# A change to a kernel

A Trainium2 kernel in raw Bass. Each change is traced through the code before it is run; then its result is given, and at the end why.

## The inputs

The reference program's inputs, by name, type and shape:

~~~text
x: float32 [6250, 256]
src: int32 [206250]
dst: int32 [206250]
edge_attr_64: float32 [206250, 64]
L0_gnn_u: float32 [64, 128]
L0_gnn_W1: float32 [448, 512]
L0_gnn_b1: float32 [512]
L0_gnn_W2: float32 [512, 256]
L0_gnn_b2: float32 [256]
L0_mix_wq: float32 [256, 256]
L0_mix_wk: float32 [256, 256]
L0_mix_wv: float32 [256, 256]
L0_mix_wo: float32 [256, 256]
L0_mix_bo: float32 [256]
L0_mix_ln_k_g: float32 [64]
L0_mix_ln_k_b: float32 [64]
L0_mix_ln_v_g: float32 [64]
L0_mix_ln_v_b: float32 [64]
L0_ffn_gamma: float32 [256]
L0_ffn_beta: float32 [256]
L0_ffn_Wr: float32 [256, 8]
L0_ffn_br: float32 [8]
L0_ffn_W1: float32 [8, 256, 512]
L0_ffn_b1: float32 [8, 512]
L0_ffn_W2: float32 [8, 512, 256]
L0_ffn_b2: float32 [8, 256]
~~~

## The kernel

This version passes the check below. Parts that the changes do not touch are left out, as marked.

~~~python
from contextlib import ExitStack, contextmanager
import concourse.bass as bass
from concourse import mybir
ALU = mybir.AluOpType
ACT = mybir.ActivationFunctionType
AX_X = mybir.AxisListType.X
F32 = mybir.dt.float32
BF16 = mybir.dt.bfloat16
I32 = mybir.dt.int32
U32 = mybir.dt.uint32
N = 6250
D = 256
EA = 64
HID = 512
HEADS, HD = 4, 64
NE = 8
EPS = 1e-5
P = 125
NT = N // P
KC = D // 128
HC = HID // 128
E = 206250
EC = E // P
SEGS = 10
SC = EC // SEGS
STEPS = 5
SLOTS = 3
CH = SC // (STEPS * SLOTS)
NB = 25
BN = N // NB
UR = 256
GROUPS = 11
NU = 2 * GROUPS * STEPS
assert (SC * P + NB * (UR - 1)) // UR <= NU
SEG_ROWS = NU * UR
ROW = EA + 2
AGG = 2 * (EA + 1)
RING = 4
LAG = RING - 2
assert GROUPS % RING == RING - 1
BEHIND = STEPS + 1
CREDIT = GROUPS
STEP_OFF = -(-2 * GROUPS // 4) * 4
PREFIX_STEP = 2
PREFIX = 1
OH = 256
FILLS = 30
K = 2
TR = 128
ET = (N * K + NE * (TR - 1)) // TR + 1
ET += ET % 2
MOVE = 5
BIG = 3.0e38
class Steps:
    def __init__(self, eng, sem):
        self.eng, self.sem, self.base, self.k = eng, sem, 0, 0
    def did(self, ins):
        ins.then_inc(self.sem, 1)
        self.k += 1
    def wait(self):
        self.eng.wait_ge(self.sem, self.base + self.k)
    @contextmanager
    def loop(self, start, end, per):
        with self.eng.Fori(start, end) as i:
            base, k = self.base, self.k
            self.base, self.k = base + k + (i - start) * per, 0
            yield i
            assert self.k == per, (self.k, per)
            self.base, self.k = base, k + (end - start) * per
def build(nc, x, src, edge_attr, gnn_u, gnn_W1, gnn_b1, gnn_W2, gnn_b2,
          wq, wk, wv, wo, bo, k_g, k_b, v_g, v_b, gamma, beta, Wr, br, W1, b1, W2, b2,
          out, buckets, x1, sorted_y, expert_out):
    with ExitStack() as ctx:
        def sb(name, shape, dt=F32):
            return ctx.enter_context(nc.sbuf_tensor(name, shape, dt))
        def psum(name, shape, dt=F32):
            return ctx.enter_context(nc.psum_tensor(name, shape, dt))
        def sem(name):
            return ctx.enter_context(nc.semaphore(name))
        x_or_xnT = sb("x_or_xnT", [128, NT * D])
        xs = x_or_xnT[0:P, :].rearrange("p (j d) -> p j d", d=D)
# ... lines 82 to 85 left out
        def carver(store, at=0):
            at = [at]
            return lambda shape, dt=F32: carve(store, at, shape, dt)
# ... lines 89 to 131 left out
        zeros = sb("zeros", [128, SEG_ROWS * ROW // 128 // FILLS])
# ... lines 133 to 160 left out
        stats = sb("stats", [P, NT, 6])
        mv = sb("mv", [P, NT, 2])
        sd = sb("sd", [P, NT])
        rstd = sb("rstd", [P, NT])
# ... lines 165 to 227 left out
        s_x = sem("s_x")
# ... lines 229 to 245 left out
        s_stats = sem("s_stats")
# ... lines 247 to 294 left out
        s_x1 = sem("s_x1")
        s_sortfill = sem("s_sortfill")
        s_b1 = sem("s_b1")
        s_chist = sem("s_chist")
# ... lines 299 to 323 left out
        ZW = SEG_ROWS * ROW // 128 // FILLS
        SFILLS = 64
        SW = ET * D // SFILLS
        assert SW * SFILLS == ET * D and SW <= ZW
        NCONST = 13
        block = ctx.enter_context(nc.Block())
        def wait_apart(eng, sem, value):
            if not isinstance(value, int):
                value = eng.to_reg(value)
            eng.wait_ge(s_const, NCONST)
            eng.wait_ge(sem, value)
        def after(eng, sem, value):
            if not (isinstance(value, int) and value <= 0):
                eng.wait_ge(sem, value)
        def in_turn(eng, step, loop=None):
            for b in range(2):
                step(b, b, 0)
            with (loop or eng.Fori)(1, NB // 2 - 1) as i:
                for a in range(2):
                    step(2 * i + a, a, i)
            for b in range(NB // 2 * 2 - 2, NB):
                step(b, b % 2, b // 2)
        def known_below(b, n):
            return isinstance(b, int) and b < n
        def known_from(b, n):
            return isinstance(b, int) and b >= n
        def experts_of(kind):
            def load(i):
                _, e = nc.values_load_multi_w_load_instructions(
                    experts3[0:1, bass.ds(i, 1), :].rearrange("p i e -> p (i e)"), engines=(kind,), min_val=0,
                    max_val=NE - 1, skip_runtime_bounds_check_because="they are cut off at NE - 1")
                return e
            return load
        def pairwise(eng, step, last, load=lambda i: (None,) * 4):
            e = load(0)
            for a in range(2):
                step(a, a, 0, e[a:])
            with eng.Fori(1, last // 2) as i:
                e = load(i)
                for a in range(2):
                    step(2 * i + a, a, i, e[a:])
        @block.sync
        def _(sp):
            def load_chunk(k, col):
                src_cols = ea_v[:, bass.ds(col * EA, CH * EA)]
                dst = stage[:, k].rearrange("p c f -> p (c f)")
                sp.dma_start(dst[0:112, :], src_cols[0:112, :]).then_inc(s_stage[k], 16)
                sp.dma_start(dst[112:P, :], src_cols[112:P, :]).then_inc(s_stage[k], 16)
            def prefill(s):
                if not isinstance(s, int) or s > 0:
                    sp.wait_ge(s_prefill, s * (FILLS * 16))
                for q in range(FILLS):
                    sp.dma_start(buck_fill[bass.ds(s, 1), :, q * ZW:(q + 1) * ZW].rearrange("s p q -> (s p) q"),
                                 zeros[:, :]).then_inc(s_prefill, 16)
            def load_unit(g, k):
                sp.wait_ge(s_group, g + 1)
                sp.dma_start(unit[:, k].rearrange("p (u j) f -> p u (j f)", u=2),
                             buck_units[bass.ds(g, 1)].rearrange("g p u q -> (g p) u q")).then_inc(s_unit[k], 16)
            sp.dma_start(pos[:, :], src.rearrange("(p t) -> p t", p=P)).then_inc(s_src, 16)
            for k in range(SLOTS):
                load_chunk(k, k * CH)
            sp.wait_ge(s_const, 1)
            prefill(0)
            for a in range(5):
                sp.dma_start(xs[:, 10 * a:10 * a + 10, :],
                             x.rearrange("(t p) d -> p t d", p=P)[:, 10 * a:10 * a + 10, :]).then_inc(s_x, 16)
            def load(dst, src_ap):
                sp.dma_start(dst, src_ap).then_inc(s_w, 16)
            for n, w in enumerate((wk, wv, wo)):
                load(raw[:, n], w.rearrange("(c p) i -> p c i", p=128))
# ... lines 394 to 402 left out
            for n, row in enumerate((k_g, k_b)):
                load(k_rows[:, n, :], row.rearrange("(a d) -> a d", a=1).to_broadcast([128, HD]))
            for n, row in enumerate((k_g, k_b, v_g, v_b)):
                for h in range(2):
                    load(kv_cols[h * HD:(h + 1) * HD, n:n + 1], row.rearrange("(p a) -> p a", a=1))
            x_tiles = x.rearrange("(j p) d -> j p d", p=P)
            x1_tiles = x1.rearrange("(j p) d -> j p d", p=P)
            def load_g(dst, src_ap):
                sp.dma_start(dst, src_ap).then_inc(s_gw, 16)
# ... lines 412 to 415 left out
            def step(s, i, units, last=False, mix2=False):
                j = (s - SEGS // 2) * (2 * STEPS) + i * 2
                if mix2:
                    for a in range(2):
                        sp.wait_ge(s_x1, (j + 1) * 16)
                        sp.dma_start(xt[:, a, :], x_tiles[bass.ds(j + a, 1)].rearrange("a p d -> (a p) d"))\
                            .then_inc(s_xt2[a], 16)
                if units:
                    for k in range(GROUPS):
                        load_unit((s * STEPS + i - BEHIND) * GROUPS + k, k)
                if not last:
                    for k in range(SLOTS):
                        sp.wait_ge(s_copied, s * (STEPS * SLOTS) + i * SLOTS + k + 1)
                        load_chunk(k, s * SC + (i * SLOTS + SLOTS + k) * CH)
                if mix2:
                    for a in range(2):
                        sp.wait_ge(s_mixed, j + a + 2)
                        sp.dma_start(x1_tiles[bass.ds(j + a, 1)].rearrange("a p d -> (a p) d"), xt[:, a, :])\
                            .then_inc(s_x1, 16)
            def scattered(s):
                for k in range(SLOTS):
                    value = (s + 1) * (STEPS * CH * 16)
                    if isinstance(s, int):
                        sp.wait_ge(s_scat[k], value)
                    else:
                        wait_apart(sp, s_scat[k], value)
            prefill(1)
            with sp.Fori(0, STEPS) as i:
                step(0, i, False)
            for first, end in ((1, 2), (2, SEGS // 2), (SEGS // 2, SEGS - 1)):
                with sp.Fori(first, end) as s:
                    prefill(s + 1)
                    step(s, 0, first > 1, mix2=first >= SEGS // 2)
                    scattered(s - 1)
                    with sp.Fori(1, STEPS) as i:
                        step(s, i, True, mix2=first >= SEGS // 2)
            sp.dma_start(sorted_y.rearrange("(p q) d -> p (q d)", p=128).rearrange("p (q w) -> p q w", w=SW),
                         zeros[:, 0:SW].unsqueeze(1).to_broadcast([128, SFILLS, SW])).then_inc(s_sortfill, 16)
            step(SEGS - 1, 0, True, mix2=True)
            scattered(SEGS - 2)
            with sp.Fori(1, STEPS - 1) as i:
                step(SEGS - 1, i, True, mix2=True)
            step(SEGS - 1, STEPS - 1, True, last=True, mix2=True)
            step(SEGS, 0, True, last=True)
            scattered(SEGS - 1)
            with sp.Fori(1, BEHIND) as i:
                step(SEGS, i, True, last=True)
            sp.wait_ge(s_x1, (NT + 1) * 16)
            x1_pairs = x1.rearrange("(b t p) d -> b p t d", p=P, t=2)
            def load_x1(b, a):
                sp.dma_start(x1t[:, a], x1_pairs[bass.ds(b, 1)].rearrange("b p t d -> (b p) t d")).then_inc(s_x1in[a], 16)
            def store_x1(b, a):
                sp.wait_ge(s_x1done, b + 1)
                sp.dma_start(x1_pairs[bass.ds(b, 1)].rearrange("b p t d -> (b p) t d"), x1t[:, a]).then_inc(s_x1out, 16)
                sp.wait_ge(s_x1out, (b + 1) * 16)
                wait_apart(sp, s_yn, b + 1)
# ... lines 472 to 477 left out
            for c in range(HC):
                sp.dma_start(W2_all.rearrange("p (e c d) -> p e c d", c=HC, d=D)[:, :, c, :],
                             W2.rearrange("e (c p) d -> p e c d", p=128)[:, :, c, :]).then_inc(s_we, 16)
            sp.dma_start(b2_rows, b2.rearrange("(a e) d -> a (e d)", a=1).to_broadcast([128, NE * D])).then_inc(s_we, 16)
            with sp.Fori(0, NB // 2 - 1) as i:
                for a in range(2):
# ... lines 484 to 490 left out
            sp.wait_ge(s_lgc, NB)
            sp.dma_start(b1_rows, b1.rearrange("(a e) h -> a (e h)", a=1).to_broadcast([128, NE * HID])).then_inc(s_b1, 16)
            for m in range(MOVE):
                sp.wait_ge(s_sent[m], NT // MOVE * K * 16)
            row_tiles = sorted_y.rearrange("(r p) d -> r p d", p=TR)
            out_tiles = expert_out.rearrange("(r p) d -> r p d", p=TR)
            def load_rows(r, a):
                sp.dma_start(row_in[:, a, :], row_tiles[bass.ds(r, 1)].rearrange("a p d -> (a p) d"))\
                    .then_inc(s_rowin[a], 16)
            def store_rows(r, a):
                sp.wait_ge(s_eyb, r + 1)
                sp.dma_start(out_tiles[bass.ds(r, 1)].rearrange("a p d -> (a p) d"), y_out[:, a, :])\
                    .then_inc(s_eout[a], 16)
            def expert_rows(r, a, i, e):
                sp.wait_ge(s_zt, r + 1)
                load_rows(r + 2, a)
                store_rows(r, a)
# ... lines 508 to 512 left out
            def combine(i):
                for m in range(MOVE):
                    after(sp, s_final[m], i * 16)
                    sp.dma_start(res[:, m, :], x1_tiles[bass.ds(i * MOVE + m, 1)].rearrange("a p d -> (a p) d"))\
                        .then_inc(s_res[m], 16)
                for m in range(MOVE):
                    sp.wait_ge(s_comb, i * MOVE + m + 1)
                    sp.dma_start(out_nodes[bass.ds(i * MOVE + m, 1)].rearrange("a p d -> (a p) d"), res[:, m, :])\
                        .then_inc(s_final[m], 16)
# ... lines 522 to 528 left out
        def _(pool):
            pool.memset(zeros[:, :], 0.0).then_inc(s_const, 1)
            for k, (free, n) in enumerate([(s_x1, 16), (s_mixed, 1), (s_ss, 1), (s_mix, 1), (s_xt, 1), (s_kvacc, 1),
                                           (s_added, RING - 1 - LAG)]):
# ... lines 533 to 548 left out
                      allow_small_or_imprecise_dtypes=True).then_inc(s_const, 1)
            pool.iota(rk_i[:, 0:SEGS], [[SEG_ROWS // 128, SEGS]], base=0, channel_multiplier=0).then_inc(s_cst2, 1)
            pool.wait_ge(s_cst2, 3)
            pool.affine_select(out=ident[:, :], in_=ident[:, :], compare_op=ALU.not_equal, fill=1.0,
                               base=0, pattern=[[-1, 128]], channel_multiplier=1).then_inc(s_const, 1)
            pool.affine_select(out=below[:, :], in_=below[:, :], compare_op=ALU.is_ge, fill=1.0,
                               base=0, pattern=[[-1, P]], channel_multiplier=1).then_inc(s_const, 1)
            pool.tensor_scalar(seg_start[:, :], rk_i[:, 0:SEGS], 128.0, 0.0, ALU.mult, ALU.add).then_inc(s_const, 1)
            with pool.Fori(0, SEGS) as s:
                wait_apart(pool, s_prefill, (s + 1) * (FILLS * 16))
                with pool.Fori(0, STEPS) as i:
                    for k in range(SLOTS):
                        c = s * (STEPS * SLOTS) + i * SLOTS + k
                        pool.wait_ge(s_copied, c + 1)
                        wait_apart(pool, s_meta, (c + 1) * 2)
                        for e in range(CH):
                            pool.indirect_dma_start(buckets[:, :], bass.IndirectOffsetOnAxis(rows_at[:, k, e:e + 1], 0),
                                                    rows[:, k, e, :], None).then_inc(s_scat[k], 16)
            pool.wait_ge(s_sortfill, 16)
            def dispatch(i):
                for m in range(MOVE):
                    wait_apart(pool, s_staged, (i * MOVE + m + 1) * 2)
                    for k in range(K):
                        pool.indirect_dma_start(sorted_y[:, :], bass.IndirectOffsetOnAxis(send_at[:, m, k:k + 1], 0),
                                                send[:, m, :], None).then_inc(s_sent[m], 16)
            with pool.Fori(0, NT // MOVE) as i:
                dispatch(i)
            for a in range(2):
                pool.wait_ge(s_eout[a], ET // 2 * 16)
            def fetch(i):
                for m in range(MOVE):
                    if not isinstance(i, int):
                        wait_apart(pool, s_comb, (i - 1) * MOVE + m + 1)
                    wait_apart(pool, s_cat, i * MOVE + m + 1)
                    for k in range(K):
                        pool.indirect_dma_start(fetched[:, m, k, :], None, expert_out[:, :],
                                                bass.IndirectOffsetOnAxis(send_at[:, m, k:k + 1], 0)).then_inc(s_fetch[m], 16)
            fetch(0)
# ... lines 587 to 589 left out
        def _(act):
            did = Steps(act, s_act)
            act.wait_ge(s_const, NCONST)
            def chunk(s, i, k):
                c = s * (STEPS * SLOTS) + i * SLOTS + k
                n = s * STEPS + i
                act.wait_ge(s_stage[k], (n + 1) * 32)
                after(act, s_scat[k], n * (CH * 16))
                nc.scalar.copy(rows[:, k, :, 0:EA], stage[:, k, :, :]).then_inc(s_copied, 1)
                col = s * SC + (i * SLOTS + k) * CH
                nc.scalar.copy(rows[:, k, :, EA + 1:ROW],
                               local[:, bass.ds(col, CH)].rearrange("p (c a) -> p c a", a=1)).then_inc(s_meta, 1)
                nc.scalar.copy(rows_at[:, k, :], pos[:, bass.ds(col, CH)]).then_inc(s_meta, 1)
            def pass1(j, a):
                act.wait_ge(s_xt, j + 2)
                pt = ps_t[:, 0:KC * P].rearrange("p (c n) -> p c n", c=KC)
                nc.scalar.copy(xnT_t[:, a], pt).then_inc(s_xtc, 1)
                nc.scalar.copy(xnT[:, bass.ds(j, 1)].rearrange("p a c n -> p (a c) n"), pt).then_inc(s_xtc, 1)
                act.wait_ge(s_kvp, j + 1)
                act.wait_ge(s_ss, j + 1)
                nc.scalar.activation(sq[:, :], ps_kv[0:P, :], ACT.Square).then_inc(s_sq, 1)
                act.wait_ge(s_ss, j + 2)
                nc.scalar.activation(hsd[:, :], ss[:, :], ACT.Sqrt, bias=eps_col[:, :], scale=1.0 / HD).then_inc(s_hsd, 1)
            def pass2(j, a):
                act.wait_ge(s_mix, j + 1)
                nc.scalar.copy(xnT_t[:, a], xnT[:, bass.ds(j, 1)].rearrange("p a c n -> p (a c) n")).then_inc(s_x2, 1)
            def step(s, i, mix, rank_first=False):
                for k in range(SLOTS):
                    chunk(s, i, k)
                for a in range(2):
                    if mix == 1:
                        pass1(s * (2 * STEPS) + i * 2 + a, a)
                    else:
                        pass2((s - SEGS // 2) * (2 * STEPS) + i * 2 + a, a)
            act.wait_ge(s_rank, 1)
            for k in range(SLOTS):
                chunk(0, 0, k)
            for n in range(3):
                act.wait_ge(s_wT, n + 1)
                dst = (w_kv[:, :, 0:D], w_kv[:, :, D:2 * D], w_oT[:, :, :])[n]
                nc.scalar.copy(dst, ps_t[:, :].rearrange("p (c d) -> p c d", c=KC)).then_inc(s_wTc, 1)
            act.wait_ge(s_stats, 1)
            nc.scalar.activation(sd[:, :], mv[:, :, 1], ACT.Sqrt, bias=eps_col[:, :]).then_inc(s_sd, 1)
            act.wait_ge(s_hb, 1)
            nc.scalar.activation(h_bias[:, :], ps_kv[:, 0:HC], ACT.Copy).then_inc(s_hbc, 1)
            for a in range(2):
                pass1(a, a)
            with act.Fori(1, STEPS) as i:
                step(0, i, 1)
            with act.Fori(1, SEGS // 2) as s:
                act.wait_ge(s_rank, s + 1)
                with act.Fori(0, STEPS) as i:
                    step(s, i, 1)
            for c in range(KC):
                act.wait_ge(s_kvo, KC)
                nc.scalar.copy(kvo[:, c, :], ps_t[:, c * D:(c + 1) * D]).then_inc(s_kvoc, 1)
            for c in range(KC):
                act.wait_ge(s_mixw, KC)
                nc.scalar.copy(mix_w[:, c, :], ps_kv[:, c * D:(c + 1) * D]).then_inc(s_mixwc, 1)
            with act.Fori(SEGS // 2, SEGS) as s:
                act.wait_ge(s_rank, s + 1)
                with act.Fori(0, STEPS) as i:
                    step(s, i, 2)
            act.wait_ge(s_gb, 1)
            nc.scalar.copy(gb_col[:, :, :], ps_t[:, 0:2 * KC].rearrange("p (n c) -> p n c", n=2)).then_inc(s_gbc, 1)
            def keep_agg(b):
                act.wait_ge(s_aggt, b + 1)
                nc.scalar.copy(aggT[:, :, :], ps_rank[0:EA, 0:2 * P].rearrange("p (t n) -> p t n", t=2)).then_inc(s_aggtc, 1)
            def relu(b, a):
                after(act, s_o, b - 1)
                for hc in range(HC):
                    if hc % 2 == 0:
                        act.wait_ge(s_h, b * 2 + hc // 2 + 1)
                    nc.scalar.activation(hT[:, a, hc].rearrange("p t n -> p (t n)"),
                                         ps_acc[hc // 2][:, (hc % 2) * BN:(hc % 2 + 1) * BN], ACT.Relu,
                                         bias=h_bias[:, hc:hc + 1]).then_inc(s_relu, 1)
            def keep_y(b, a):
                act.wait_ge(s_yn, b + 1)
                nc.scalar.copy(xs[:, bass.ds(b * 2, 2), :], y2[:, a]).then_inc(s_keep, 1)
                after(act, s_lg, b)
                act.wait_ge(s_yt, b + 1)
                for c in range(KC):
                    nc.scalar.activation(ynT[:, c].rearrange("p t n -> p (t n)"), ps_t[:, c * BN:(c + 1) * BN],
                                         ACT.Identity, scale=gb_col[:, 0, c:c + 1],
                                         bias=gb_col[:, 1, c:c + 1]).then_inc(s_ytc, 1)
            def keep_logits(b):
                act.wait_ge(s_lg, b + 1)
                nc.scalar.copy(logits[:, bass.ds(b * 2, 2), :],
                               ps_kv[0:P, 0:2 * NE].rearrange("p (t e) -> p t e", t=2)).then_inc(s_lgc, 1)
            def bucket(b, a, i):
                if not known_from(b, NB - 1):
                    relu(b + 1, 1 - a)
                if not known_below(b, 2):
                    keep_logits(b - 2)
                if not known_from(b, NB - 2):
                    keep_agg(b + 2)
                if not known_below(b, 1):
                    keep_y(b - 1, 1 - a)
                act.wait_ge(s_mv2, b + 1)
                nc.scalar.activation(sd2[:, :], mv2[:, :, 1], ACT.Sqrt, bias=eps2_col[:, :], scale=1.0 + EPS).then_inc(s_sd2, 1)
# ... lines 690 to 698 left out
            def stage_rows(i):
                for m in range(MOVE):
                    after(act, s_sent[m], i * (K * 16))
                    t = i * MOVE + m
                    nc.scalar.copy(send[:, m, :], xs[:, bass.ds(t, 1), :].rearrange("p a d -> p (a d)")).then_inc(s_staged, 1)
                    nc.scalar.copy(send_at[:, m, :], place[:, :, bass.ds(t, 1)].rearrange("p k a -> p (k a)")).then_inc(s_staged, 1)
# ... lines 705 to 708 left out
            def scale_rows(r, a):
                act.wait_ge(s_zt, r + 1)
                after(act, s_eh, r - 1)
                for c in range(KC):
                    nc.scalar.activation(zT[:, a, c, :], ps_t[:, c * TR:(c + 1) * TR], ACT.Identity,
                                         scale=gb_col[:, 0, c:c + 1], bias=gb_col[:, 1, c:c + 1]).then_inc(s_ztc, 1)
            def gelu(r, a):
                act.wait_ge(s_ehb, r + 1)
                after(act, s_gt, r - 1)
                nc.scalar.activation(hg[:, a, :], hb[:, a, :], ACT.Gelu).then_inc(s_gelu, 1)
            def expert_tile(r, a, i, e):
                gelu(r + 1, 1 - a)
                scale_rows(r + 2, a)
# ... lines 722 to 728 left out
            def place_back(i):
                for m in range(MOVE):
                    after(act, s_fetch[m], i * (K * 16))
                    nc.scalar.copy(send_at[:, m, :],
                                   place[:, :, bass.ds(i * MOVE + m, 1)].rearrange("p k a -> p (k a)")).then_inc(s_cat, 1)
# ... lines 734 to 737 left out
        def _(dve):
            did = Steps(dve, s_dve)
            v = nc.vector
            def rank_stages(s):
# ... lines 742 to 773 left out
                did.did(v.tensor_copy(hist[:, 0:1], up_to[:, 0:1]))
                v.tensor_tensor(hist[:, 1:], up_to[:, 1:], up_to[:, 0:NB - 1], ALU.subtract).then_inc(s_hist, 1)
                yield PREFIX
                dve.wait_ge(s_prefix, s + 1)
# ... lines 778 to 821 left out
                v.tensor_scalar(agg_off[:, bass.ds(s * (STEPS * STEP_OFF), STEPS * STEP_OFF)]
                                .rearrange("p (i u) -> p i u", i=STEPS)[:, :, late:2 * GROUPS],
                                started[:, :, 0:2 * GROUPS - late], float(AGG), None, ALU.mult).then_inc(s_rank, 1)
                if isinstance(s, int):
                    dve.wait_ge(s_rank, s + 1)
                else:
                    wait_apart(dve, s_rank, s + 1)
            def rank(s):
                for _ in rank_stages(s):
                    pass
            RANK = 25
            def pair(n, k, offs):
# ... lines 834 to 837 left out
                for t in range(3):
                    v.tensor_scalar(onehot[:, k % RING, t, :], node_iota[:, :], unit[:, k, t, EA + 1:ROW], None,
                                    ALU.is_equal)
                add_unit(g - LAG, (k - LAG) % GROUPS, 0, offs[2 * k])
                v.tensor_scalar(onehot[:, k % RING, 3, :], node_iota[:, :], unit[:, k, 3, EA + 1:ROW], None,
                                ALU.is_equal)
                did.wait()
                v.tensor_tensor(rest_lo[:, k % RING], rest[:, k % RING], rest_hi[:, k % RING], ALU.subtract)\
                    .then_inc(s_onehot, 1)
                add_unit(g - LAG, (k - LAG) % GROUPS, 1, offs[2 * k + 1])
            aggf = agg[:, :, :].rearrange("p b f -> p (b f)")
            def slots_of(n):
                _, offs = nc.values_load_multi_w_load_instructions(
                    agg_off[0:1, bass.ds(n * STEP_OFF, STEP_OFF)], engines=(mybir.EngineType.DVE,),
                    min_val=0, max_val=NB * AGG, skip_runtime_bounds_check_because="rank() writes only slots' offsets")
                return offs
            def add_unit(g, k, u, off):
                if u == 0:
                    dve.wait_ge(s_group, g + CREDIT + 1)
                    dve.wait_ge(s_added, g + RING - 1)
                slot = aggf[:, bass.ds(off, AGG)]
                add = v.tensor_tensor(slot, slot, ps_g[k % RING][0:P, u * AGG:(u + 1) * AGG], ALU.add)
                if u == 0:
                    did.did(add)
                else:
                    add.then_inc(s_added, 1)
            def mix_stages(j, a):
                def normalise():
                    dve.wait_ge(s_xt, j + 1)
                    v.tensor_scalar(xn[:, a], xs[:, bass.ds(j, 1), :].rearrange("p a d -> p (a d)"),
                                    mv[:, bass.ds(j, 1), 0], rstd[:, bass.ds(j, 1)],
                                    ALU.subtract, ALU.mult).then_inc(s_xn, 1)
                def squares():
                    dve.wait_ge(s_sq, j + 1)
                    v.tensor_reduce(ss[:, :], sq[:, :].rearrange("p (h d) -> p h d", d=HD), AX_X, ALU.add)\
                        .then_inc(s_ss, 1)
                def kv():
                    dve.wait_ge(s_hsd, j + 1)
                    did.did(v.reciprocal(hrs[:, :], hsd[:, :]))
                    did.wait()
                    dve.wait_ge(s_kvacc, j + 1)
                    dst = kvn[:, a].rearrange("p (h d) -> p h d", d=HD)
                    v.tensor_tensor(dst, ps_kv[0:P, :].rearrange("p (h d) -> p h d", d=HD),
                                    hrs[:, :].unsqueeze(2).to_broadcast([P, 8, HD]), ALU.mult).then_inc(s_kvn, 1)
                return {0: normalise, 3: squares, 4: kv}
            def mix2(j, a, n):
                dve.wait_ge(s_mix, j + 2)
                dve.wait_ge(s_xt2[a], (n + 1) * 16)
                v.tensor_tensor(xt[:, a], xt[:, a], ps_kv[0:P, a * D:(a + 1) * D], ALU.add).then_inc(s_mixed, 1)
            def step(s, i, mix, groups, ranking=None):
                if mix == 1:
                    j = s * (2 * STEPS) + i * 2
                    todo = mix_stages(j, 0)
                    todo.update({k + 5: f for k, f in mix_stages(j + 1, 1).items()})
                elif mix == 2:
                    j = (s - SEGS // 2) * (2 * STEPS) + i * 2
                    n2 = (s - SEGS // 2) * STEPS + i
                    todo = {2: lambda: mix2(j, 0, n2), 7: lambda: mix2(j + 1, 1, n2)}
                else:
                    todo = {}
                n = s * STEPS + i - BEHIND
                for k in range(GROUPS):
                    if groups:
                        if k == 0:
                            offs = slots_of(n)
                        pair(n, k, offs)
                    if k in todo:
                        todo[k]()
                    if ranking is not None:
                        ranking(i)
            def segment(s, mix, groups):
                stages = rank_stages(s + 1)
                at_prefix = []
                def ranking(i):
                    if at_prefix and i < PREFIX_STEP:
                        return
                    if next(stages, None) is PREFIX:
                        at_prefix.append(True)
                for i in range(STEPS):
                    step(s, i, mix, groups and not (isinstance(s, int) and s * STEPS + i < BEHIND), ranking)
                    if i == PREFIX_STEP - 1:
                        assert at_prefix
                assert next(stages, PREFIX + 1) == PREFIX + 1
            G_STEP = 2 * GROUPS
            M_STEP = 2
            did.did(v.memset(agg_off[:, :], NB * AGG))
            did.did(v.memset(agg[:, 0:1, :], 0.0))
            v.memset(agg[:, 1:, :], 0.0).then_inc(s_group, CREDIT)
            for k in range(GROUPS - LAG, GROUPS):
                did.did(v.memset(ps_g[k % RING][:, :], 0.0))
            dve.wait_ge(s_const, NCONST)
            dve.wait_ge(s_src, 16)
            rank(0)
            dve.wait_ge(s_wTc, 2)
            for c in range(KC):
                wc = w_kv[:, c].rearrange("p (h d) -> p h d", d=HD)
                did.did(v.tensor_reduce(csum[:, c], wc, AX_X, ALU.add))
            did.wait()
            did.did(v.tensor_scalar(csum[:, :, :], csum[:, :, :], 1.0 / HD, None, ALU.mult))
            did.wait()
            for c in range(KC):
                wc = w_kv[:, c].rearrange("p (h d) -> p h d", d=HD)
                last = v.tensor_tensor(wc, wc, csum[:, c].unsqueeze(2).to_broadcast([128, 8, HD]), ALU.subtract)
                last.then_inc(s_wkv, 1)
            dve.wait_ge(s_x, 80)
            with did.loop(0, NT, 1) as j:
                did.did(v.bn_stats(stats[:, bass.ds(j, 1), :].rearrange("p a d -> p (a d)"),
                                   xs[:, bass.ds(j, 1), :].rearrange("p a d -> p (a d)")))
            did.wait()
            did.did(v.tensor_tensor(mv[:, :, 0], stats[:, :, 1], stats[:, :, 4], ALU.add))
            did.did(v.tensor_tensor(mv[:, :, 1], stats[:, :, 1], stats[:, :, 4], ALU.subtract))
            did.did(v.tensor_tensor(rstd[:, :], stats[:, :, 2], stats[:, :, 5], ALU.add))
            did.wait()
            did.did(v.tensor_scalar(mv[:, :, 0], mv[:, :, 0], 0.5, None, ALU.mult))
            did.did(v.tensor_tensor(sd[:, :], mv[:, :, 1], mv[:, :, 1], ALU.mult))
            did.wait()
            did.did(v.tensor_scalar(sd[:, :], sd[:, :], 0.25, None, ALU.mult))
            did.wait()
            v.scalar_tensor_tensor(mv[:, :, 1], rstd[:, :], 1.0 / D, sd[:, :], ALU.mult, ALU.add).then_inc(s_stats, 1)
            dve.wait_ge(s_sd, 1)
            did.did(v.reciprocal(rstd[:, :], sd[:, :]))
            did.wait()
            segment(0, 1, False)
            segment(1, 1, True)
            with did.loop(2, SEGS // 2, RANK + STEPS * (M_STEP + G_STEP)) as s:
                segment(s, 1, True)
            dve.wait_ge(s_kvacc, NT + 1)
            did.did(v.memset(kv_sb[:, :, :], 0.0))
            did.wait()
            did.did(v.tensor_copy(kv_sums[:, :], ps_sums))
            did.did(v.tensor_scalar(k_shift[:, KC:], kv_cols[:, 1:2], float(N), None, ALU.mult))
            did.wait()
            for c in range(KC):
                did.did(v.scalar_tensor_tensor(k_shift[:, c:c + 1], kv_sums[:, c:c + 1], kv_cols[:, 0:1],
                                               k_shift[:, KC:], ALU.mult, ALU.add))
            did.wait()
            v.tensor_copy(kvo[:, 0, :].rearrange("p (c n) -> p c n", c=KC),
                          k_shift[:, 0:KC].unsqueeze(2).to_broadcast([128, KC, 128])).then_inc(s_kshift, 1)
            blocks = [(c, slice(HD * h, HD * h + HD)) for c in range(KC) for h in range(2)]
            for c, r in blocks:
                did.did(v.tensor_tensor(kv_sb[r, c, r], ps_vk[c][r, r], k_rows[r, 0, :], ALU.mult))
# ... lines 979 to 983 left out
            for c, r in blocks:
                did.did(v.tensor_scalar(kv_sb[r, c, r], kv_sb[r, c, r], kv_cols[r, 2:3], None, ALU.mult))
            did.wait()
            dve.wait_ge(s_krow, 1)
# ... lines 988 to 991 left out
            for c, r in blocks:
                v.tensor_scalar(kv_sb[r, c, r], kv_sb[r, c, r], 1.0 / N, None, ALU.mult).then_inc(s_kvsb, 1)
            with did.loop(SEGS // 2, SEGS - 1, RANK + STEPS * G_STEP) as s:
                segment(s, 2, True)
# ... lines 996 to 1005 left out
            def network(b):
                sums = agg[:, bass.ds(b, 1), :].rearrange("p b (h f) -> p (b h) f", h=2)
                did.did(v.tensor_scalar(cnt[:, :], sums[:, :, EA], 1.0, None, ALU.max))
                did.wait()
                did.did(v.reciprocal(rcnt[:, :], cnt[:, :]))
                did.wait()
                after(dve, s_aggt, b)
                v.tensor_tensor(aggn[:, :, :], sums[:, :, 0:EA], rcnt[:, :].unsqueeze(2).to_broadcast([P, 2, EA]),
                                ALU.mult).then_inc(s_aggn, 1)
            def bucket(b, a, i):
# ... lines 1016 to 1024 left out
                v.bn_aggr(mv2[:, 1, :], st[:, 1, :]).then_inc(s_mv2, 1)
                if not known_from(b, NB - 3):
                    network(b + 3)
                dve.wait_ge(s_mv2, b + 1)
# ... lines 1029 to 1033 left out
                for q in range(2):
                    end = v.tensor_scalar(y2[:, a, q, :], x1t[:, a, q, :], mv2[:, q, 0:1], rs2[:, q:q + 1],
                                          ALU.subtract, ALU.mult)
                end.then_inc(s_yn, 1)
            for b in range(3):
# ... lines 1039 to 1044 left out
            did.wait()
            experts = expert_iota[:, :].unsqueeze(1).to_broadcast([P, NT, NE])
            for k in range(K):
                vals = (logits, left)[k]
                did.did(v.tensor_reduce(top[:, k, 0, :], vals[:, :, :], AX_X, ALU.max))
                did.wait()
                did.did(v.tensor_tensor(tmp[:, :, :], vals[:, :, :],
# ... lines 1052 to 1062 left out
                if k == 0:
# ... lines 1064 to 1066 left out
                    did.wait()
            v.tensor_tensor(top[:, 1, 0, :], top[:, 1, 0, :], top[:, 0, 0, :], ALU.subtract).then_inc(s_diff, 1)
            v.tensor_reduce(hist[:, 0:NE], best[:, :, :], AX_X, ALU.add).then_inc(s_chist, 1)
            flat = best[:, :, :].rearrange("p e t -> p (e t)")
            did.did(v.tensor_tensor_scan(at[:, :, :].rearrange("p e t -> p (e t)"), flat, flat, 0.0, ALU.add, ALU.max))
# ... lines 1072 to 1107 left out
            with nc.allow_low_precision(reason="whole numbers below 2^24"):
                v.tensor_reduce(place[:, :, :].rearrange("p k t -> p (k t)"), at[:, :, :].rearrange("p e t -> p t e"),
                                AX_X, ALU.add).then_inc(s_place, 1)
            def add_b1(r, a, e):
                dve.wait_ge(s_eh, r + 1)
                after(dve, s_gelu, r - 1)
                v.tensor_tensor(hb[:, a, :], ps_acc[a][:, :], b1_rows[:, bass.ds(e * HID, HID)], ALU.add).then_inc(s_ehb, 1)
            def keep_gT(r, a):
                dve.wait_ge(s_gt, r + 1)
                after(dve, s_ey, r - 1)
                v.tensor_copy(hgT[:, a].rearrange("p c n -> p (c n)"), ps_g[a][:, :]).then_inc(s_gtc, 1)
            def add_b2(r, a, i, e):
                dve.wait_ge(s_ey, r + 1)
                after(dve, s_eout[a], i * 16)
                v.tensor_tensor(y_out[:, a, :], ps_y[a][:, 0:D], b2_rows[:, bass.ds(e * D, D)], ALU.add).then_inc(s_eyb, 1)
            def expert_tile(r, a, i, e):
                add_b1(r + 1, 1 - a, e[1])
                add_b2(r, a, i, e[0])
                keep_gT(r + 1, 1 - a)
# ... lines 1127 to 1148 left out
        def _(pe):
            t = nc.tensor
            pe.wait_ge(s_const, NCONST)
            def rank(s):
                pe.wait_ge(s_hist, s + 1)
                pe.wait_ge(s_rank, s)
                t.matmul(ps_rank[0:P, 0:NB], below[:, :], hist[:, :], start=True, stop=True)
                t.matmul(ps_rank[0:P, NB:2 * NB], ones[:, :], hist[:, :], start=True, stop=True).then_inc(s_prefix, 1)
# ... lines 1157 to 1169 left out
            def project(j, a, first=False):
                pe.wait_ge(s_xn, j + 1)
                pe.wait_ge(s_xtc, 2 * j)
                for c in range(KC):
                    last = t.transpose(ps_t[:, c * P:(c + 1) * P], xn[:, a, c * 128:(c + 1) * 128], ident[0:P, 0:P])
                last.then_inc(s_xt, 1)
                pe.wait_ge(s_xtc, 2 * j + 2)
                pe.wait_ge(s_kvn, j)
                for c in range(KC):
                    last = t.matmul(ps_kv[0:P, :], xnT_t[:, a, c, :], w_kv[:, c, :], start=(c == 0), stop=(c == KC - 1))
                last.then_inc(s_kvp, 1)
            def accumulate(j, a, start):
                pe.wait_ge(s_kvn, j + 1)
                for c in range(KC):
                    last = t.matmul(ps_vk[c], kvn[:, a, D + 128 * c:D + 128 * c + 128],
                                    kvn[:, a, 128 * c:128 * c + 128], start=start and c == 0, stop=False,
                                    skip_group_check=True)
                    for n in range(2):
                        last = t.matmul(ps_sums[:, n * KC + c:n * KC + c + 1],
                                        kvn[:, a, n * D + 128 * c:n * D + 128 * c + 128], ones[:, 0:1],
                                        start=False, stop=False, skip_group_check=True)
                last.then_inc(s_kvacc, 1)
            def mix2(j, a):
                pe.wait_ge(s_x2, j + 1)
                pe.wait_ge(s_mixed, j + 1)
                o = ps_kv[0:P, a * D:(a + 1) * D]
                for c in range(KC):
                    t.matmul(o, xnT_t[:, a, c, :], mix_w[:, c, :], start=(c == 0), stop=False)
                for r in range(2):
                    last = t.matmul(o, ones[0:1, :], bias_rows[0:1, r, :], start=False, stop=(r == 1))
                last.then_inc(s_mix, 1)
            def step(s, i, mix, groups, first=False):
                if mix == 1:
                    j = s * (2 * STEPS) + i * 2
                    todo = {0: lambda: project(j, 0), 5: lambda: project(j + 1, 1),
                            6: lambda: accumulate(j, 0, first), 10: lambda: accumulate(j + 1, 1, False)}
                elif mix == 2:
                    j = (s - SEGS // 2) * (2 * STEPS) + i * 2
                    todo = {1: lambda: mix2(j, 0), 6: lambda: mix2(j + 1, 1)}
                else:
                    todo = {}
                n = s * STEPS + i - BEHIND
                for k in range(GROUPS):
                    if groups:
                        pair(n * GROUPS + k, k)
                    if k in todo:
                        todo[k]()
            rank(0)
            pe.wait_ge(s_w, 22 * 16)
            for n in range(3):
                pe.wait_ge(s_wTc, n)
                for ci in range(KC):
                    for co in range(KC):
# ... lines 1223 to 1229 left out
            last.then_inc(s_hb, 1)
            pe.wait_ge(s_wkv, 2)
            pe.wait_ge(s_wTc, 3)
            pe.wait_ge(s_hbc, 1)
            step(0, 0, 1, False, first=True)
# ... lines 1235 to 1287 left out
            def means_T(b):
                after(pe, s_aggtc, b)
                wait_apart(pe, s_aggn, b + 1)
                for a in range(2):
                    end = t.transpose(ps_rank[0:EA, a * P:(a + 1) * P], aggn[:, a, :], ident[0:P, 0:P])
                end.then_inc(s_aggt, 1)
# ... lines 1294 to 1306 left out
            def network_out(b, a):
                pe.wait_ge(s_relu, (b + 1) * HC)
                after(pe, s_x1done, b)
                for q in range(2):
                    for hc in range(HC):
                        end = t.matmul(ps_g[0][0:P, q * D:(q + 1) * D], hT[:, a, hc, q, :], w2[:, hc, :],
                                       start=(hc == 0), stop=(hc == HC - 1))
                end.then_inc(s_o, 1)
            def y_T(b, a):
                after(pe, s_ytc, b * KC)
                wait_apart(pe, s_yn, b + 1)
                for q in range(2):
                    for c in range(KC):
                        end = t.transpose(ps_t[:, c * BN + q * P:c * BN + (q + 1) * P],
                                          y2[:, a, q, c * 128:(c + 1) * 128], ident[0:P, 0:P])
                end.then_inc(s_yt, 1)
            def router(b):
                after(pe, s_lgc, b)
                pe.wait_ge(s_ytc, (b + 1) * KC)
                for q in range(2):
                    o = ps_kv[0:P, q * NE:(q + 1) * NE]
                    for c in range(KC):
                        t.matmul(o, ynT[:, c, q, :], w_r[:, c, :], start=(c == 0), stop=False)
                    end = t.matmul(o, ones[0:1, :], br_row[:, :], start=False, stop=True)
                end.then_inc(s_lg, 1)
            def bucket(b, a, i):
                if not known_from(b, NB - 1):
                    hidden_T(b + 1)
                if not known_below(b, 2):
                    router(b - 2)
                network_out(b, a)
                if not known_from(b, NB - 2):
                    means_T(b + 2)
                if not known_below(b, 1):
                    y_T(b - 1, 1 - a)
# ... lines 1342 to 1351 left out
            def rows_T(r, a, i):
                pe.wait_ge(s_rowin[a], (i + 1) * 16)
                after(pe, s_ztc, r * KC)
                for c in range(KC):
                    last = t.transpose(ps_t[:, c * TR:(c + 1) * TR], row_in[:, a, c * 128:(c + 1) * 128], ident[:, :])
                last.then_inc(s_zt, 1)
            def hidden(r, a, e):
                pe.wait_ge(s_ztc, (r + 1) * KC)
                after(pe, s_ehb, r - 1)
                for c in range(KC):
                    last = t.matmul(ps_acc[a][:, :], zT[:, a, c, :], W1_all[:, bass.ds(e * (KC * HID) + c * HID, HID)],
                                    start=(c == 0), stop=(c == KC - 1))
                last.then_inc(s_eh, 1)
            def gelu_T(r, a):
                pe.wait_ge(s_gelu, r + 1)
                after(pe, s_gtc, r - 1)
                for c in range(HC):
                    last = t.transpose(ps_g[a][:, c * TR:(c + 1) * TR], hg[:, a, c * 128:(c + 1) * 128], ident[:, :])
                last.then_inc(s_gt, 1)
            def outputs(r, a, e):
                pe.wait_ge(s_gtc, r + 1)
                after(pe, s_eyb, r - 1)
                for c in range(HC):
                    last = t.matmul(ps_y[a][:, 0:D], hgT[:, a, c, :], W2_all[:, bass.ds(e * (HC * D) + c * D, D)],
                                    start=(c == 0), stop=(c == HC - 1))
                last.then_inc(s_ey, 1)
            def expert_tile(r, a, i, e):
                hidden(r + 1, 1 - a, e[1])
                outputs(r, a, e[0])
                rows_T(r + 2, a, i + 1)
                gelu_T(r + 1, 1 - a)
# ... lines 1383 to 1395 left out
_INS = ["x", "src", "edge_attr_64", "L0_gnn_u", "L0_gnn_W1", "L0_gnn_b1", "L0_gnn_W2", "L0_gnn_b2",
# ... lines 1397 to 1399 left out
def kernel(**inputs):
# ... lines 1401 to 1406 left out
    for name in _INS:
        a = _np.ascontiguousarray(inputs[name])
        arrays[f"in_{name}_dram"] = a
        args.append(nc.dram_tensor(f"in_{name}_dram", a.shape, _mybir.dt.from_np(a.dtype), kind="ExternalInput").ap())
    args.append(nc.dram_tensor("out_0_dram", (N, D), F32, kind="ExternalOutput").ap())
    args.append(nc.dram_tensor("buckets", (SEGS * SEG_ROWS, ROW), F32, kind="Internal").ap())
    args.append(nc.dram_tensor("x1", (N, D), F32, kind="Internal").ap())
    args.append(nc.dram_tensor("sorted_y", (ET * TR, D), F32, kind="Internal").ap())
    args.append(nc.dram_tensor("expert_out", (ET * TR, D), F32, kind="Internal").ap())
# ... lines 1416 to 1419 left out
~~~

## The check

Each version is built for the chip and then run in the instruction-level simulator with its race detector on. The run must end, and the outputs must be finite and agree with the reference within bounds. A version can fail by a data race, a semaphore race, a deadlock, NaN or inf, wrong values, a read of memory that it has not written, or a refusal by the build. The simulator fills memory that was never written with NaN and refuses most reads of bytes that still belong to an earlier tile. The race detector takes semaphore waits and drains, with what follows from them, as order. Queue order serves between TensorE's matmuls and transposes, except in the row-tile case below; on another engine it does not order a compute instruction's write after an earlier compute instruction's read, whatever the distance. It also counts as data races, when nothing orders them, two engines on one PSUM bank and 32-partition quadrant, reads included; two matmuls from different row tiles of one tiling mode into one bank and quadrant; and two Pool instructions in which different Q7 cores both read or both write the same 16 partitions, the cores being counted from each operand's start partition. A wait on an engine's compute instruction covers its earlier compute instructions. Most reads of SBUF or PSUM bytes last written under another tensor's name are refused, padding included.

## Change 1, to the kernel above

~~~diff
--- before.py
+++ after.py
@@ -369,9 +369,14 @@
                 dst = stage[:, k].rearrange("p c f -> p (c f)")
                 sp.dma_start(dst[0:112, :], src_cols[0:112, :]).then_inc(s_stage[k], 16)
                 sp.dma_start(dst[112:P, :], src_cols[112:P, :]).then_inc(s_stage[k], 16)
+            sort_fill = sorted_y.rearrange("(p q) d -> p (q d)", p=128).rearrange("p (q w) -> p q w", w=SW)
             def prefill(s):
                 if not isinstance(s, int) or s > 0:
                     sp.wait_ge(s_prefill, s * (FILLS * 16))
+                if not isinstance(s, int):
+                    part_of = SFILLS // (SEGS - 2)
+                    sp.dma_start(sort_fill[:, bass.ds((s - 2) * part_of, part_of), :],
+                                 zeros[:, 0:SW].unsqueeze(1).to_broadcast([128, part_of, SW])).then_inc(s_sortfill, 16)
                 for q in range(FILLS):
                     sp.dma_start(buck_fill[bass.ds(s, 1), :, q * ZW:(q + 1) * ZW].rearrange("s p q -> (s p) q"),
                                  zeros[:, :]).then_inc(s_prefill, 16)
@@ -449,8 +454,6 @@
                     scattered(s - 1)
                     with sp.Fori(1, STEPS) as i:
                         step(s, i, True, mix2=first >= SEGS // 2)
-            sp.dma_start(sorted_y.rearrange("(p q) d -> p (q d)", p=128).rearrange("p (q w) -> p q w", w=SW),
-                         zeros[:, 0:SW].unsqueeze(1).to_broadcast([128, SFILLS, SW])).then_inc(s_sortfill, 16)
             step(SEGS - 1, 0, True, mix2=True)
             scattered(SEGS - 2)
             with sp.Fori(1, STEPS - 1) as i:
@@ -564,7 +567,7 @@
                         for e in range(CH):
                             pool.indirect_dma_start(buckets[:, :], bass.IndirectOffsetOnAxis(rows_at[:, k, e:e + 1], 0),
                                                     rows[:, k, e, :], None).then_inc(s_scat[k], 16)
-            pool.wait_ge(s_sortfill, 16)
+            pool.wait_ge(s_sortfill, (SEGS - 2) * 16)
             def dispatch(i):
                 for m in range(MOVE):
                     wait_apart(pool, s_staged, (i * MOVE + m + 1) * 2)
@@ -628,13 +631,15 @@
                 act.wait_ge(s_wT, n + 1)
                 dst = (w_kv[:, :, 0:D], w_kv[:, :, D:2 * D], w_oT[:, :, :])[n]
                 nc.scalar.copy(dst, ps_t[:, :].rearrange("p (c d) -> p c d", c=KC)).then_inc(s_wTc, 1)
+            for k in range(SLOTS):
+                chunk(0, 1, k)
             act.wait_ge(s_stats, 1)
             nc.scalar.activation(sd[:, :], mv[:, :, 1], ACT.Sqrt, bias=eps_col[:, :]).then_inc(s_sd, 1)
             act.wait_ge(s_hb, 1)
             nc.scalar.activation(h_bias[:, :], ps_kv[:, 0:HC], ACT.Copy).then_inc(s_hbc, 1)
-            for a in range(2):
-                pass1(a, a)
-            with act.Fori(1, STEPS) as i:
+            for j in range(4):
+                pass1(j, j % 2)
+            with act.Fori(2, STEPS) as i:
                 step(0, i, 1)
             with act.Fori(1, SEGS // 2) as s:
                 act.wait_ge(s_rank, s + 1)
@@ -928,6 +933,21 @@
             dve.wait_ge(s_const, NCONST)
             dve.wait_ge(s_src, 16)
             rank(0)
+            dve.wait_ge(s_x, 80)
+            with did.loop(0, NT, 1) as j:
+                did.did(v.bn_stats(stats[:, bass.ds(j, 1), :].rearrange("p a d -> p (a d)"),
+                                   xs[:, bass.ds(j, 1), :].rearrange("p a d -> p (a d)")))
+            did.wait()
+            did.did(v.tensor_tensor(mv[:, :, 0], stats[:, :, 1], stats[:, :, 4], ALU.add))
+            did.did(v.tensor_tensor(mv[:, :, 1], stats[:, :, 1], stats[:, :, 4], ALU.subtract))
+            did.did(v.tensor_tensor(rstd[:, :], stats[:, :, 2], stats[:, :, 5], ALU.add))
+            did.wait()
+            did.did(v.tensor_scalar(mv[:, :, 0], mv[:, :, 0], 0.5, None, ALU.mult))
+            did.did(v.tensor_tensor(sd[:, :], mv[:, :, 1], mv[:, :, 1], ALU.mult))
+            did.wait()
+            did.did(v.tensor_scalar(sd[:, :], sd[:, :], 0.25, None, ALU.mult))
+            did.wait()
+            v.scalar_tensor_tensor(mv[:, :, 1], rstd[:, :], 1.0 / D, sd[:, :], ALU.mult, ALU.add).then_inc(s_stats, 1)
             dve.wait_ge(s_wTc, 2)
             for c in range(KC):
                 wc = w_kv[:, c].rearrange("p (h d) -> p h d", d=HD)
@@ -939,21 +959,6 @@
                 wc = w_kv[:, c].rearrange("p (h d) -> p h d", d=HD)
                 last = v.tensor_tensor(wc, wc, csum[:, c].unsqueeze(2).to_broadcast([128, 8, HD]), ALU.subtract)
                 last.then_inc(s_wkv, 1)
-            dve.wait_ge(s_x, 80)
-            with did.loop(0, NT, 1) as j:
-                did.did(v.bn_stats(stats[:, bass.ds(j, 1), :].rearrange("p a d -> p (a d)"),
-                                   xs[:, bass.ds(j, 1), :].rearrange("p a d -> p (a d)")))
-            did.wait()
-            did.did(v.tensor_tensor(mv[:, :, 0], stats[:, :, 1], stats[:, :, 4], ALU.add))
-            did.did(v.tensor_tensor(mv[:, :, 1], stats[:, :, 1], stats[:, :, 4], ALU.subtract))
-            did.did(v.tensor_tensor(rstd[:, :], stats[:, :, 2], stats[:, :, 5], ALU.add))
-            did.wait()
-            did.did(v.tensor_scalar(mv[:, :, 0], mv[:, :, 0], 0.5, None, ALU.mult))
-            did.did(v.tensor_tensor(sd[:, :], mv[:, :, 1], mv[:, :, 1], ALU.mult))
-            did.wait()
-            did.did(v.tensor_scalar(sd[:, :], sd[:, :], 0.25, None, ALU.mult))
-            did.wait()
-            v.scalar_tensor_tensor(mv[:, :, 1], rstd[:, :], 1.0 / D, sd[:, :], ALU.mult, ALU.add).then_inc(s_stats, 1)
             dve.wait_ge(s_sd, 1)
             did.did(v.reciprocal(rstd[:, :], sd[:, :]))
             did.wait()
~~~

### Trace

1. The diff, hunk by hunk.
 - SP `prefill`: a new `sort_fill` view of `sorted_y`. When `s` is not a Python int, one DMA of `part_of` column blocks from `zeros`, `s_sortfill` +16.
 - SP main: the single whole-`sorted_y` fill is removed.
 - Pool: the `s_sortfill` wait goes from 16 to `(SEGS - 2) * 16`.
 - ACT: `chunk(0, 1, k)` moves ahead of the `s_stats` wait; `pass1` runs for j = 0..3 unrolled; the loop starts at 2. Touches `rows`, `rows_at`, `s_copied`, `s_meta`.
 - DVE: the statistics block (`stats`, `mv`, `sd`, `rstd`, `s_stats`) moves ahead of the `s_wTc` wait and the `w_kv` centring.

2. Sizes of the fill. ET = (12500 + 1016)//128 + 1 = 105 + 1 = 106, already even. SW = 106*256/64 = 424 and ZW = 28160*66/128/30 = 484, so `zeros[:, 0:SW]` is inside the tensor. `sorted_y` has 13568 rows, 106 per p, 27136 floats = 64 * 424. `part_of` = 64//8 = 8. Both sides are [128, 8, 424]; a source step of zero is legal, since the Trainium skill allows a DMA source to repeat. The outer size of 128 spreads it over 16 engines, and 8 runs per partition are far below the descriptor limit.

3. Does the set of calls cover all 64 blocks? `prefill(0)` and `prefill(1)` are ints and skip the fill. The loops (1,2), (2,5), (5,9) call `prefill(s + 1)`, giving 2; 3, 4, 5; 6, 7, 8, 9. The block starts are 0; 8, 16, 24; 32, 40, 48, 56; the last ends at 64. That is 8 DMAs, no overlap and no gap, 8*16 = 128 = `(SEGS - 2) * 16`. The count depends on `Fori(1, 2)` yielding a loop value rather than an int for its single trip. If it yielded an int, one part would be skipped and Pool would stop at 112. The code treats Fori values as runtime values (`scattered` separates the int case from the other), and peeled trips are written out with literals. No printed line folds a single trip, so eight is the supported count.

4. Can the new semaphore use be met by the wrong increments? The skill warns that a partial count does not identify a DMA. The only printed wait is for 128, the total, so all 128 increments are needed. `s_prefill` is not touched: `sp.wait_ge(s_prefill, s * (FILLS * 16))` still counts only bucket fills.

5. Who writes `zeros` and `sorted_y`? `zeros` is written by Pool's memset with `s_const` +1, and SP does `sp.wait_ge(s_const, 1)` before `prefill(0)`; the new reads come later on SP's stream. The reads end no later than the removed DMA's position allowed. Pool's scatters into `sorted_y` follow `pool.wait_ge(s_sortfill, (SEGS - 2) * 16)`, and `load_rows` follows the waits on `s_sent[m]`. No printed line touches `sorted_y` earlier. The 8 fills write disjoint bytes.

6. ACT `chunk(0, 1, k)`: is it a cycle? It has c = 3 + k, n = 1. It waits `s_stage[k]` >= 64 and `s_scat[k]` >= 176 (CH = 165/15 = 11). The second stage load comes from SP `step(0, 0)`, waiting `s_copied` >= k + 1, met by `chunk(0, 0, k)` already issued. SP before that waits only `s_const` >= 1 and `s_prefill` >= 480 in the printed lines; lines 394-402 and 412-415 are left out. Pool's 11 scatters need `s_prefill` 480, `s_copied` >= k + 1 and `s_meta` >= 2(k + 1), the last two from chunk (0, 0). Neither SP nor Pool waits there for `s_sd`, `s_hbc` or a `pass1` result. PE waits for `s_hbc` later, while PE's earlier `s_wT` increments are what ACT consumed before this chunk. No cycle appears.

7. Are the chunk's buffers safe? `rows[:, k]` and `rows_at[:, k]` are overwritten after `after(act, s_scat[k], 176)`, when all 11 DMAs have completed. No further increment of `s_scat[k]` can arrive until `s_copied` reaches 4 + k, so the wait is exact. `stage[:, k]` is reloaded only after `s_copied` >= 4 + k. `local` and `pos` columns 33..65 belong to segment 0, covered by the `s_rank` >= 1 wait. The counts still come in order c = 0..5; the loop from i = 2 continues at c = 6. Middle trip i = 3 gives c = 9..11, last i = 4 gives 12..14: none is skipped or doubled.

8. `pass1` unrolled: j = 0, 1, 2, 3 with a = 0, 1, 0, 1; the old loop at i = 1 gave j = 2, 3 with the same a. The loop now begins at j = 4. Does losing the copies between pass1(1) and pass1(2) expose an overwrite? pass1(2) waits `s_xt` >= 4, i.e. the free 1 plus projects 0, 1, 2. Project 2 follows project 0's matmuls on PE, so `xnT_t[:, 0]` has been read. `sq` is written after `s_ss` >= 3, the free one plus squares 0 and 1. `hsd` for j = 2 follows `s_ss` >= 4, set by squares(2), which comes after kv(1)'s reciprocal and `did.wait()` on DVE. These waits order everything without the chunk.

9. Could `xnT` overwrite `xs` before the statistics read it? The write in `pass1` follows `s_xt`, hence project, hence `s_xn` from `normalise`, which is after the DVE statistics and their waits. The statistics are now even earlier. The carve of `xnT` is left out, but the relation of tile j's write to tile j's normalise is unaltered.

10. DVE statistics moved: `xs` is guarded by `dve.wait_ge(s_x, 80)`, and SP's five loads give 5*16 = 80. The bn_stats loop adds 50 to `did`, followed by `did.wait()`. Then `mv`, `rstd`; wait; `mv0`, `sd`; wait; `sd` scaled; wait; the final op increments `s_stats`. The block's inner waits moved with it. `Steps.loop` restores an int base and k + 50, so the later `csum` waits count correctly.

11. What became adjacent? After `s_stats`, ACT may overwrite `sd` and read `mv`; DVE then works on `csum` and `w_kv` only, disjoint tensors. `csum` reads of `w_kv` follow `s_wTc` >= 2, and its in-place ops are split by `did.wait()`. The reciprocal writes `rstd`, last read by the op that raised `s_stats`; ACT waited for it and raised `s_sd`, which DVE waits for. That closes write after read. PE still waits `s_wkv` >= 2 before its first project. `normalise` comes after the reciprocal's `did.wait()`.

12. Does the new DVE order deadlock? DVE needs `s_x` (SP only), then `s_wTc` 2 (ACT after PE's transposes, which need `s_w`), then `s_sd` (ACT after chunk (0, 1) and `s_stats`). PE's `s_wkv` wait needs DVE's centring, which comes before the `s_sd` wait. Everything runs forward. No operand is new in kind and no storage is added.

13. Weighing: no fault follows from the printed lines. The riskiest new access is the split fill of `sorted_y`, closed by Pool's wait for all 128 increments; for the early chunk it is `after(act, s_scat[k], n * (CH * 16))`. What remains is the single-trip `Fori` and any unseen user of `zeros`. The forecast is a pass.

Verdict before the run: it passes the check (chance of passing: 88 in 100).

### Result

The version deadlocked.

~~~text
DeadlockException: Deadlock detected!
simulate(): machine quiescent with 9 timeline(s) still parked — deadlock:
  The program has branches, so an instruction said to be still to come may never run.
  Core 0: PL is stuck at I-2217 (RegisterMove): s_sortfill (Sem185) is 112 and must be >= 128. Everything found on this core that adds to it has run; SP I-920 (DMACopy, kernel.py:378) is the last in program order.
  Core 0: SP is stuck at I-1903 (EventSemaphore, just before kernel.py:501): s_sent0 (Sem193) is 0 and must be >= 320. PL I-2231 (DMACopy, kernel.py:575) would add 16, but comes 5 instructions after I-2217, where PL is stuck; 1 more instruction would add to it.
  Core 0: PE is stuck at I-13745 (Matmult, kernel.py:1361): s_rowin0 (Sem198) is 0 and must be >= 16. SP I-1905 (DMACopy, kernel.py:501) would add 16, but comes 2 instructions after I-1903, where SP is stuck; 2 more instructions would add to it.
  Core 0: ACT is stuck at I-14435 (FusedRegOps, just before kernel.py:708): s_sent0 (Sem193) is 0 and must be >= 32. PL I-2231 (DMACopy, kernel.py:575) would add 16, but comes 5 instructions after I-2217, where PL is stuck; 1 more instruction would add to it.
  Core 0: DVE is stuck at I-14895 (FusedRegOps, just before kernel.py:1119): s_eh (Sem202) is 0 and must be >= 1. PE I-13774 (Matmult, kernel.py:1367) would add 1, but comes 9 instructions after I-13745, where PE is stuck; 5 more instructions would add to it.
~~~

## Trying a fix

Step 3 named this fault and rejected it: `Fori(1, 2)` hands its single trip an int, so `prefill(2)` skips its part. Seven fills give `s_sortfill` 112; PL, stuck at I-2217, needs 128. The test must admit int 2 while still excluding 0 and 1.

~~~diff
--- before.py
+++ after.py
@@ -374,5 +374,5 @@
                 if not isinstance(s, int) or s > 0:
                     sp.wait_ge(s_prefill, s * (FILLS * 16))
-                if not isinstance(s, int):
+                if not isinstance(s, int) or s > 1:
                     part_of = SFILLS // (SEGS - 2)
                     sp.dma_start(sort_fill[:, bass.ds((s - 2) * part_of, part_of), :],
~~~

`prefill(2)` now fills blocks 0 to 7, and the seven loop-valued calls fill 8 to 63. Eight DMAs give the 128 that Pool awaits, while `prefill(0)` and `prefill(1)` still skip. The int start takes the same `bass.ds` form as the bucket fills. The remaining risk is a later fault hidden by the deadlock, since expert dispatch had not run; its printed lines are unchanged apart from the wait. Chance of passing: 93 in 100.

The patched version passed the check.

The pass bears out that segment 2's part was the missing one, and the patched version was not run on a chip. The patch cures the fault: the missing part is now issued, and Pool's wait keeps its full total, so no check is loosened. It adds no wait and gives up no part of the change; the fill stays spread over segments 2 to 9. The reordered ACT and DVE blocks passed along with it, not alone.

## Why change 1 failed

The rule is from the code and the message: a wait must not exceed the increments issued, and a Python `if` settles while the program is built whether an instruction exists at all. Before the change, one unconditional DMA filled all of `sorted_y` and Pool waited for its 16, so no loop value's type could alter the count. A chip would hang too: the built program holds too few increments for the wait (chip not run).

The trace in hindsight. Step 3 went wrong. It worked out the exact failure, "one part would be skipped and Pool would stop at 112", then closed it with "No printed line folds a single trip, so eight is the supported count". That is an absence taken as proof.

The printed code did not settle it. `scattered` branches on `isinstance(s, int)`, but waits for the same value on either path, so it works whichever a Fori yields. The new guard used the type of `s` to mean "segment 2 or later", and a count that had to be exactly eight rested on it. The fold itself is not printed; the dependence on it is, and the patched version removes it for segment 2.

Step 13 kept the single-trip `Fori` as a remaining risk, yet still forecast a pass at 88. Step 4's "all 128 increments are needed" was right about the wait, but whether they would all come rested on step 3. Step 12 asked only about the DVE order, and for that it holds.

To carry over. Where a change chooses by `isinstance(s, int)` whether to issue an instruction whose increment a later wait counts, work out the count for a single-trip `Fori` both as an int and as a loop value, and treat a shortfall in either as open.
